# A change to a kernel

A Trainium2 kernel in Tile for eight cores. Each change is traced through the code before it is run; then its result is given, and at the end why.

## The inputs

From the reference program:

~~~python
kernel_name = 'mk_recurrent_d1_jaxref_r4_7fe1a6'
~~~

The reference program's inputs, by name, type and shape, before any split over the cores:

~~~text
L0_attn_u: bfloat16 [8, 1024, 256]
L0_attn_in_proj_w: bfloat16 [1156, 256]
L0_attn_conv_w: bfloat16 [640, 4]
L0_attn_conv_b: bfloat16 [640]
L0_attn_dt_bias: bfloat16 [4]
L0_attn_A_log: bfloat16 [4]
L0_attn_D: bfloat16 [4]
L0_attn_rms_w: bfloat16 [512]
L0_attn_out_w: bfloat16 [256, 512]
L0_ffn_gate_w: bfloat16 [16, 256]
L0_ffn_w_gate: bfloat16 [16, 256, 128]
L0_ffn_w_up: bfloat16 [16, 256, 128]
L0_ffn_w_down: bfloat16 [16, 128, 256]
L0_ffn_ws_gate: bfloat16 [256, 128]
L0_ffn_ws_up: bfloat16 [256, 128]
L0_ffn_ws_down: bfloat16 [128, 256]
~~~

## The kernel

This version passes the check below. Lines that stand in the diff are not repeated here, as marked.

~~~python
import concourse.bass as bass
import concourse.tile as tile
from concourse import mybir
from concourse.libnrt import (
    PhysicalAddress,
    get_dma_mask_from_physical,
    logical_to_physical_core_id,
)
AF = mybir.ActivationFunctionType
OP = mybir.AluOpType
BF = mybir.dt.bfloat16
F32 = mybir.dt.float32
I32 = mybir.dt.int32
U32 = mybir.dt.uint32
AX = mybir.AxisListType
ET = mybir.EngineType
L = 1024
H = 256
# ... lines 19 to 25 stand in the diff
    nc = tc.nc
    out = outs[0]
    u = ins["L0_attn_u"]
    V, S, G, T = nc.vector, nc.scalar, nc.gpsimd, nc.tensor
    order = mybir.DependencyInfo(mybir.DependencyClass.NoSync, mybir.DependencyReason.DATA)
    def after(inst, dep):
        tc.add_manual_dep(inst.ins, dep.ins.name, order, reason="engine order")
    with (
# ... lines 34 to 39 stand in the diff
        def mm():
# ... lines 41 to 72 stand in the diff
            for i, nm in enumerate(("w_gate", "w_up")):
                nc.sync.dma_start(out=W[:, 0:E, i, k * 128 : (k + 1) * 128], in_=ins["L0_ffn_" + nm][:, k * 128 : (k + 1) * 128, :].rearrange("e p m -> p e m"))
        nc.sync.dma_start(out=W[:, 0:E, 2], in_=ins["L0_ffn_w_down"][:].rearrange("e p h -> p e h"))
        ident = cp.tile([128, 128], BF, name="ident")
        tri = cp.tile([128, 128], BF, name="tri")
# ... lines 78 to 98 stand in the diff
            V.bn_stats(out=st[:, c, :], in_=x[:, c, :])
# ... lines 100 to 109 stand in the diff
            for q in range(2):
                ps = tpb()
                for hh in range(2):
                    for c in range(4):
                        T.transpose(ps[:, (hh * 4 + c) * 128 : (hh * 4 + c + 1) * 128], src[:, q * 4 + c, hh * 128 : (hh + 1) * 128], ident[:])
                copy(out=dst[:, :, q * 512 : (q + 1) * 512], in_=ps[:].rearrange("p (a b) -> p a b", a=2))
        gdT = cp.tile([128, 2, 20], BF, name="gdT")
        ps = tpb()
        for hh in range(2):
            T.transpose(ps[:, hh * 20 : hh * 20 + 20], small[:, hh * 128 : (hh + 1) * 128], ident[0:20, 0:20])
        S.copy(out=gdT[:], in_=ps[:, 0:40].rearrange("p (a b) -> p a b", a=2))
        transpose_tokens(x, xT, S.copy)
        WT = cp.tile([128, 2, 1152], BF, name="WT")
        for e0, ne in ((5, 4), (4, 1), (0, 4)):
            ps = tpb()
            for hh in range(2):
                for e in range(ne):
                    T.transpose(ps[:, (hh * ne + e) * 128 : (hh * ne + e + 1) * 128], winp[:, e0 + e, hh * 128 : (hh + 1) * 128], ident[:])
            S.copy(out=WT[:, :, e0 * 128 : (e0 + ne) * 128], in_=ps[:, 0 : 256 * ne].rearrange("p (a b) -> p a b", a=2))
        sgps = mm()
        for hh in range(2):
            T.matmul(sgps[:, 0:16], lhsT=ones[:], rhs=gdT[:, hh, 0:16], start=(hh == 0), stop=(hh == 1))
        sgw = cp.tile([128, E], F32, name="sgw")
        S.copy(out=sgw[:], in_=sgps[:, 0:16])
        lps = mm()
        for c in range(8):
            for hh in range(2):
                T.matmul(lps[:, c * E : (c + 1) * E], lhsT=xT[:, hh, c * 128 : (c + 1) * 128], rhs=gdT[:, hh, 0:16], start=(hh == 0), stop=(hh == 1))
        lg = cp.tile([128, 8, E], F32, name="lg")
        V.tensor_tensor(out=lg[:], in0=sgw[:, None, :].broadcast_to([128, 8, E]), in1=nmean[:, :, None].broadcast_to([128, 8, E]), op=OP.mult)
        V.tensor_tensor(out=lg[:], in0=lg[:], in1=lps[:, 0:128].rearrange("p (c e) -> p c e", c=8), op=OP.add)
        mx = cp.tile([128, 8, 8], F32, name="mx")
        ix = cp.tile([128, 8, 8], U32, name="ix")
        for c in range(8):
            V.max(out=mx[:, c, :], in_=lg[:, c, :])
            V.max_index(out=ix[:, c, :], in_max=mx[:, c, :], in_values=lg[:, c, :])
        ixf = cp.tile([128, 8, 2], F32, name="ixf")
        V.tensor_copy(out=ixf[:], in_=ix[:, :, 0:2])
        oh = cp.tile([128, 2, 8, E], BF, name="oh")
        for k in range(2):
            V.tensor_tensor(out=oh[:, k], in0=ioe[:, None, :].broadcast_to([128, 8, E]), in1=ixf[:, :, k : k + 1].broadcast_to([128, 8, E]), op=OP.is_equal)
        msk = cp.tile([128, 8, E], BF, name="msk")
        V.tensor_tensor(out=msk[:], in0=oh[:, 0], in1=oh[:, 1], op=OP.add)
        rps = mm()
        T.matmul(rps[:, 0:128], lhsT=slt[:], rhs=msk[:].rearrange("p c e -> p (c e)"), start=True, stop=False, skip_group_check=True)
        for c in range(7):
            T.matmul(rps[:, (c + 1) * E : 128].rearrange("p (c e) -> p c e", e=E), lhsT=ones[:], rhs=msk[:, c : c + 1, :].broadcast_to([128, 7 - c, E]), start=False, stop=(c == 6), skip_group_check=True)
        nps = mm()
        for c in range(8):
            T.matmul(nps[:, 0:E], lhsT=ones[:], rhs=msk[:, c, :], start=(c == 0), stop=(c == 7))
        nbi = cp.tile([128, E], I32, name="nbi")
        V.tensor_scalar(out=nbi[:], in0=nps[:, 0:E], scalar1=127.0, scalar2=None, op0=OP.add)
        V.tensor_single_scalar(out=nbi[:], in_=nbi[:], scalar=7, op=OP.arith_shift_right)
        nbf = cp.tile([128, E], F32, name="nbf")
        V.tensor_copy(out=nbf[:], in_=nbi[:])
        one16 = cp.tile([128, E], F32, name="one16")
        V.memset(one16[:], 1.0)
        incl = cp.tile([128, E], F32, name="incl")
        V.tensor_tensor_scan(out=incl[:], data0=one16[:], data1=nbf[:], initial=0.0, op0=OP.mult, op1=OP.add)
        offs = cp.tile([128, E], F32, name="offs")
        V.tensor_tensor(out=offs[:], in0=incl[:], in1=nbf[:], op=OP.subtract)
        V.tensor_scalar(out=offs[:], in0=offs[:], scalar1=128.0, scalar2=None, op0=OP.mult)
        rk = cp.tile([128, 8, E], F32, name="rk")
        V.tensor_tensor(out=rk[:], in0=rps[:, 0:128].rearrange("p (c e) -> p c e", c=8), in1=offs[:, None, :].broadcast_to([128, 8, E]), op=OP.add)
        rk2 = cp.tile([128, 2, 8, E], F32, name="rk2")
        V.tensor_tensor(out=rk2[:], in0=oh[:], in1=rk[:, None].broadcast_to([128, 2, 8, E]), op=OP.mult)
        posf = cp.tile([128, 2, 8], F32, name="posf")
        V.reduce_sum(out=posf[:], in_=rk2[:], axis=AX.X)
        pos = cp.tile([128, 2, 8], I32, name="pos")
        V.tensor_copy(out=pos[:], in_=posf[:])
        cmp = cp.tile([1, 32, E], F32, name="cmp")
        V.tensor_tensor(out=cmp[:], in0=incl[0:1, None, :].broadcast_to([1, 32, E]), in1=iob[:, :, None].broadcast_to([1, 32, E]), op=OP.is_le)
        bxf = cp.tile([1, 32], F32, name="bxf")
        V.reduce_sum(out=bxf[:], in_=cmp[:], axis=AX.X)
        bx = cp.tile([1, 32], I32, name="bx")
        V.tensor_copy(out=bx[:], in_=bxf[:])
        for c in range(8):
            V.tensor_scalar(out=xn[:, c, :], in0=x[:, c, :], scalar1=nmean[:, c : c + 1], scalar2=rstd[:, c : c + 1], op0=OP.add, op1=OP.mult)
        transpose_tokens(xn, xnT, V.tensor_copy)
        dps = mm()
        for c in range(8):
            for hh in range(2):
                T.matmul(dps[:, c * NH : (c + 1) * NH], lhsT=xnT[:, hh, c * 128 : (c + 1) * 128], rhs=gdT[:, hh, 16:20], start=(hh == 0), stop=(hh == 1))
        dtr = cp.tile([128, 8, NH], F32, name="dtr")
        V.tensor_tensor(out=dtr[:], in0=dps[:, 0:32].rearrange("p (c h) -> p c h", c=8), in1=hv[:, None, 0, :].broadcast_to([128, 8, NH]), op=OP.add)
        sp_i = S.activation(dtr[:], dtr[:], AF.Softplus)
        ea = cp.tile([128, NH], F32, name="ea")
# ... lines 197 to 231 stand in the diff
        V.tensor_scalar(out=sg[:], in0=sg[:], scalar1=-87.0, scalar2=None, op0=OP.max)
        last_exp = S.activation(sg[:], sg[:], AF.Exp, scale=-1.0)
        V.tensor_scalar(out=sg[:], in0=sg[:], scalar1=1.0, scalar2=None, op0=OP.add)
        V.reciprocal(out=sg[:], in_=sg[:])
        ssum = cp.tile([128, 8], F32, name="ssum")
        V.tensor_tensor(out=ssum[:], in0=sg[:, :, 0], in1=sg[:, :, 1], op=OP.add)
        V.tensor_scalar(out=ssum[:], in0=ssum[:], scalar1=1e-20, scalar2=None, op0=OP.add)
        V.reciprocal(out=ssum[:], in_=ssum[:])
        rw = cp.tile([128, 8, 2], F32, name="rw")
        V.tensor_tensor(out=rw[:], in0=sg[:], in1=ssum[:, :, None].broadcast_to([128, 8, 2]), op=OP.mult)
# ... lines 242 to 252 stand in the diff
                if c + k > 0:
                    tc.declare_no_dep(i.ins, group="sc", reason="distinct rows")
                tc.add_to_no_dep_group("sc", i.ins)
        _, regs = nc.values_load_multi_w_load_instructions(bx[0:1, 0:NB], engines=[ET.PE], min_val=0, max_val=E, skip_runtime_bounds_check_because="a count over 16 experts")
        def expert_group(b0):
            n = min(4, NB - b0)
            xb = xp.tile([128, 4, H], BF, name="xb")
            nc.sync.dma_start(out=xb[:, 0:n, :], in_=xs[b0 * 128 : (b0 + n) * 128, :].rearrange("(b p) h -> p b h", p=128))
            eob = xp.tile([128, 4, H], BF, name="eob")
            tp = tpb()
            for hh in range(2):
                for b in range(n):
                    T.transpose(tp[:, (hh * 4 + b) * 128 : (hh * 4 + b + 1) * 128], xb[:, b, hh * 128 : (hh + 1) * 128], ident[:])
            xt = wp.tile([128, 2, 4, 128], BF, name="xt")
            V.tensor_copy(out=xt[:, :, 0:n, :], in_=tp[:].rearrange("p (a b i) -> p a b i", a=2, b=4)[:, :, 0:n, :])
            gu = (mm(), mm())
            for b in range(n):
                for w in range(2):
                    for hh in range(2):
                        T.matmul(gu[w][:, b * 128 : (b + 1) * 128], lhsT=W[:, bass.ds(regs[b0 + b], 1), w, hh * 128 : (hh + 1) * 128].rearrange("p o m -> p (o m)"), rhs=xt[:, hh, b, :], start=(hh == 0), stop=(hh == 1))
            a = wp.tile([128, 512], BF, name="a")
            after(S.activation(a[:, 0 : n * 128], gu[0][:, 0 : n * 128], AF.Silu), last_exp)
            am = wp.tile([128, 512], BF, name="am")
            V.tensor_tensor(out=am[:, 0 : n * 128], in0=a[:, 0 : n * 128], in1=gu[1][:, 0 : n * 128], op=OP.mult)
            for b in range(0, n, 2):
                m = min(2, n - b)
                o = mm()
                for j in range(m):
# ... lines 281 to 295 stand in the diff
        CT0 = cp.tile([128, L], BF, name="CT0")
        G.memset(CT0[64:128, :], 0.0)
        ash = cp.tile([128, L], BF, name="ash")
        def project(q):
            sl = slice(q * 512, (q + 1) * 512)
            for e in (4, 0, 1, 2, 3):
# ... lines 302 to 308 stand in the diff
                after(S.activation(xc[:, e, sl], ps[:], AF.Silu, bias=cbT[:, e : e + 1]), last_exp)
            nc.sync.dma_start(out=CT0[0:64, sl], in_=xc[64:128, 4, sl])
            for h in range(NH):
                ps = mm()
                for hh in range(2):
                    T.matmul(ps[:], lhsT=WT[:, hh, h * 128 : (h + 1) * 128], rhs=xnT[:, hh, sl], start=(hh == 0), stop=(hh == 1))
                after(S.activation(zt[:, h, sl], ps[:], AF.Tanh, scale=0.5), last_exp)
        def shared(q):
            sl = slice(q * 512, (q + 1) * 512)
            gu = (mm(), mm())
            for w in range(2):
                for hh in range(2):
                    T.matmul(gu[w][:], lhsT=W[:, E, w, hh * 128 : (hh + 1) * 128], rhs=xnT[:, hh, sl], start=(hh == 0), stop=(hh == 1))
            a = wp.tile([128, 512], BF, name="a")
            after(S.activation(a[:], gu[0][:], AF.Silu), last_exp)
            V.tensor_tensor(out=ash[:, sl], in0=a[:], in1=gu[1][:], op=OP.mult)
        s_all = cp.tile([128, 8, H], BF, name="s_all")
        rr = cp.tile([128, 8], F32, name="rr")
# ... lines 327 to 349 stand in the diff
            yp = mm()
            for h in range(NH):
                o = yp[:, h * 128 : (h + 1) * 128]
# ... lines 353 to 410 stand in the diff
                    lg0 = arm.logical
                    base = lg0 - lg0 % 8
                    phys = [logical_to_physical_core_id(base + r, arm.node_id_4, trn_type="TRN2") for r in range(8)]
                    masks = [get_dma_mask_from_physical(phys[r], phys[0]) for r in range(8)]
                    if lg0 % 8 == 0:
# ... lines 416 to 424 stand in the diff
~~~

## The check

Each version is built for the chip and then run in the instruction-level simulator with its race detector on. The run must end, and the outputs must be finite and agree with the reference within bounds. A version can fail by a data race, a semaphore race, a deadlock, NaN or inf, wrong values, a read of memory that it has not written, or a refusal by the build. The simulator fills memory that was never written with NaN and refuses most reads of bytes that still belong to an earlier tile. Tile gives a tile its slot at its first write; tiles of one tag take their slots in the order in which the code first writes them, while other ready work may be reordered; a deadlock over slots is found when the kernel is built.

## Change 1, to the kernel above

~~~diff
--- before.py
+++ after.py
@@ -19,7 +19,7 @@
 NH = 4
 E = 16
 NB = 31
-PIECES = [(0, 3), (3, 6), (6, 8)]
+PIECES = [(0, 2), (2, 4), (4, 6), (6, 8)]
 def input_shard_spec():
     return {"L0_attn_u": (("core_a", "core_b", "hbm"), None, None)}
 def kernel(tc, ins, outs):
@@ -34,6 +34,8 @@
         tc.tile_pool(name="const", bufs=1) as cp,
         tc.tile_pool(name="work", bufs=2) as wp,
         tc.tile_pool(name="xp", bufs=3) as xp,
+        tc.tile_pool(name="rp", bufs=1) as rp,
+        tc.tile_pool(name="xbp", bufs=3) as xbp,
         tc.tile_pool(name="ps", bufs=6, space=bass.MemoryType.PSUM) as pp,
         tc.tile_pool(name="pst", bufs=2, space=bass.MemoryType.PSUM) as pt,
     ):
@@ -41,32 +43,39 @@
             return pp.tile([128, 512], F32, name="mm")
         def tpb():
             return pt.tile([128, 1024], BF, name="tpb")
+        wi = ins["L0_attn_in_proj_w"]
         x = cp.tile([128, 8, H], BF, name="x")
+        small = cp.tile([20, H], BF, name="small")
+        cw = cp.tile([128, 5, 4], BF, name="cw")
+        hv = cp.tile([128, 3, NH], BF, name="hv")
+        winp = cp.tile([128, 9, H], BF, name="winp")
+        cbT = cp.tile([128, 5], BF, name="cbT")
+        ow = cp.tile([128, 2, 512], BF, name="ow")
+        rmsw = cp.tile([128, 4], BF, name="rmsw")
+        W = cp.tile([128, E + 1, 3, 256], BF, name="W")
         for c in range(0, 8, 2):
-            nc.sync.dma_start(
+            (nc.sync, nc.scalar)[c // 2 % 2].dma_start(
                 out=x[:, c : c + 2, :],
                 in_=u[0, c * 128 : (c + 2) * 128, :].rearrange("(c p) h -> p c h", p=128),
             )
-        wi = ins["L0_attn_in_proj_w"]
-        small = cp.tile([20, H], BF, name="small")
         nc.scalar.dma_start(out=small[0:16, :], in_=ins["L0_ffn_gate_w"][:, :])
-        nc.scalar.dma_start(out=small[16:20, :], in_=wi[1152:1156, :])
-        cw = cp.tile([128, 5, 4], BF, name="cw")
+        nc.sync.dma_start(out=small[16:20, :], in_=wi[1152:1156, :])
         nc.scalar.dma_start(out=cw[:], in_=ins["L0_attn_conv_w"][:, :].rearrange("(e p) k -> p e k", p=128))
-        hv = cp.tile([128, 3, NH], BF, name="hv")
-        nc.scalar.dma_start(out=hv[:, 0, :], in_=ins["L0_attn_dt_bias"][:].partition_broadcast(128))
-        nc.scalar.dma_start(out=hv[:, 1, :], in_=ins["L0_attn_A_log"][:].partition_broadcast(128))
-        nc.scalar.dma_start(out=hv[:, 2, :], in_=ins["L0_attn_D"][:].partition_broadcast(128))
-        winp = cp.tile([128, 9, H], BF, name="winp")
-        nc.sync.dma_start(out=winp[:], in_=wi[0:1152, :].rearrange("(e p) h -> p e h", p=128))
-        cbT = cp.tile([128, 5], BF, name="cbT")
+        xs = nc.dram_tensor("xs", [NB * 128, H], BF)
+        eo = nc.dram_tensor("eo", [NB * 128, H], BF)
+        zz = cp.tile([128, H], BF, name="zz")
+        V.memset(zz[:].bitcast(U32), 0)
+        for b in range(0, NB, 8):
+            n = min(8, NB - b)
+            nc.scalar.dma_start(out=xs[b * 128 : (b + n) * 128, :].rearrange("(b p) h -> p b h", p=128), in_=zz[:, None, :].broadcast_to([128, n, H]))
+        nc.sync.dma_start(out=winp[:, 4:9, :], in_=wi[512:1152, :].rearrange("(e p) h -> p e h", p=128))
+        nc.sync.dma_start(out=winp[:, 0:4, :], in_=wi[0:512, :].rearrange("(e p) h -> p e h", p=128))
+        for i, nm in enumerate(("dt_bias", "A_log", "D")):
+            nc.sync.dma_start(out=hv[:, i, :], in_=ins["L0_attn_" + nm][:].partition_broadcast(128))
         nc.sync.dma_start(out=cbT[:], in_=ins["L0_attn_conv_b"][:].rearrange("(e p) -> p e", p=128))
-        ow = cp.tile([128, 2, 512], BF, name="ow")
+        nc.sync.dma_start(out=rmsw[:], in_=ins["L0_attn_rms_w"][:].rearrange("(c p) -> p c", p=128))
         nc.sync.dma_start(out=ow[:], in_=ins["L0_attn_out_w"][:, :].rearrange("(o p) c -> p o c", p=128))
-        rmsw = cp.tile([128, 4], BF, name="rmsw")
-        nc.sync.dma_start(out=rmsw[:], in_=ins["L0_attn_rms_w"][:].rearrange("(c p) -> p c", p=128))
-        W = cp.tile([128, E + 1, 3, 256], BF, name="W")
-        for i, (nm, sh) in enumerate((("w_gate", "ws_gate"), ("w_up", "ws_up"))):
+        for i, sh in enumerate(("ws_gate", "ws_up")):
             nc.sync.dma_start(out=W[:, E, i].rearrange("p (k m) -> p k m", k=2), in_=ins["L0_ffn_" + sh][:, :].rearrange("(k p) m -> p k m", p=128))
         nc.sync.dma_start(out=W[:, E, 2], in_=ins["L0_ffn_ws_down"][:, :])
         for k in range(2):
@@ -78,21 +87,33 @@
         ustr = cp.tile([128, 128], BF, name="ustr")
         slt = cp.tile([128, 128], BF, name="slt")
         ones = cp.tile([128, 128], BF, name="ones")
+        nones = cp.tile([128, 128], BF, name="nones")
         V.memset(ones[:], 1.0)
+        V.memset(nones[:], -1.0)
         G.affine_select(out=ident[:], in_=ones[:], pattern=[[-1, 128]], compare_op=OP.is_equal, fill=0.0, base=0, channel_multiplier=1)
+        ioe = cp.tile([128, E], F32, name="ioe")
+        G.iota(ioe[:], pattern=[[1, E]], base=0, channel_multiplier=0, allow_small_or_imprecise_dtypes=True)
+        iob = cp.tile([1, 32], F32, name="iob")
+        G.iota(iob[:], pattern=[[1, 32]], base=0, channel_multiplier=0, allow_small_or_imprecise_dtypes=True)
+        G.affine_select(out=slt[:], in_=ones[:], pattern=[[1, 128]], compare_op=OP.is_gt, fill=0.0, base=0, channel_multiplier=-1)
         G.affine_select(out=tri[:], in_=ones[:], pattern=[[1, 128]], compare_op=OP.is_ge, fill=0.0, base=0, channel_multiplier=-1)
         G.affine_select(out=ustr[:], in_=ones[:], pattern=[[-1, 128]], compare_op=OP.is_gt, fill=0.0, base=0, channel_multiplier=1)
-        G.affine_select(out=slt[:], in_=ones[:], pattern=[[1, 128]], compare_op=OP.is_gt, fill=0.0, base=0, channel_multiplier=-1)
+        nbig = cp.tile([128, 128], BF, name="nbig")
+        V.tensor_scalar(out=nbig[:], in0=ident[:], scalar1=-32768.0, scalar2=None, op0=OP.mult)
+        hm = cp.tile([128, 8], F32, name="hm")
+        V.memset(hm[:], -0.5)
+        eps5 = cp.tile([128, 1], F32, name="eps5")
+        V.memset(eps5[:], 1e-5)
+        m32 = cp.tile([128, 32], BF, name="m32")
+        V.memset(m32[:], 0.0)
+        for part in range(3):
+            G.affine_select(out=m32[part * 32 : part * 32 + 32, :], in_=nones[part * 32 : part * 32 + 32, 0:32], pattern=[[-1, 32]], compare_op=OP.is_equal, fill=0.0, base=0, channel_multiplier=1)
+        maskn = rp.tile([128, 4096], BF, name="r8b")
+        G.tensor_copy(out=maskn[:].rearrange("p (a i) -> p a i", i=128), in_=m32[:, :, None].broadcast_to([128, 32, 128]))
         dg = cp.tile([128, 20, 128], BF, name="dg")
         G.affine_select(out=dg[:], in_=cw[:].rearrange("p e k -> p (e k)")[:, :, None].broadcast_to([128, 20, 128]), pattern=[[0, 20], [-1, 128]], compare_op=OP.is_equal, fill=0.0, base=0, channel_multiplier=1)
         DI = cp.tile([128, NH, 128], BF, name="DI")
         G.affine_select(out=DI[:], in_=hv[:, 2, :, None].broadcast_to([128, NH, 128]), pattern=[[0, NH], [-1, 128]], compare_op=OP.is_equal, fill=0.0, base=0, channel_multiplier=1)
-        ioe = cp.tile([128, E], F32, name="ioe")
-        G.iota(ioe[:], pattern=[[1, E]], base=0, channel_multiplier=0, allow_small_or_imprecise_dtypes=True)
-        iob = cp.tile([1, 32], F32, name="iob")
-        G.iota(iob[:], pattern=[[1, 32]], base=0, channel_multiplier=0, allow_small_or_imprecise_dtypes=True)
-        hm = cp.tile([128, 8], F32, name="hm")
-        V.memset(hm[:], -0.5)
         st = cp.tile([128, 8, 6], F32, name="st")
         mv = cp.tile([128, 8, 2], F32, name="mv")
         for c in range(8):
@@ -100,10 +121,10 @@
             V.bn_aggr(out=mv[:, c, :], in_=st[:, c, :])
         rstd = cp.tile([128, 8], F32, name="rstd")
         nmean = cp.tile([128, 8], F32, name="nmean")
-        V.tensor_scalar(out=rstd[:], in0=mv[:, :, 1], scalar1=1e-5, scalar2=None, op0=OP.add)
-        G.tensor_tensor(out=rstd[:], in0=rstd[:], in1=hm[:], op=OP.pow)
+        S.activation(rstd[:], mv[:, :, 1], AF.Sqrt, bias=eps5[:])
+        V.reciprocal(out=rstd[:], in_=rstd[:])
         V.tensor_scalar(out=nmean[:], in0=mv[:, :, 0], scalar1=-1.0, scalar2=None, op0=OP.mult)
-        xT = cp.tile([128, 2, L], BF, name="xT")
+        xT = rp.tile([128, 2048], BF, name="r4")[:].rearrange("p (a b) -> p a b", a=2)
         xn = cp.tile([128, 8, H], BF, name="xn")
         xnT = cp.tile([128, 2, L], BF, name="xnT")
         def transpose_tokens(src, dst, copy):
@@ -197,35 +218,42 @@
         after(S.activation(ea[:], hv[:, 1, :], AF.Exp), sp_i)
         dta = cp.tile([128, 8, NH], F32, name="dta")
         V.tensor_tensor(out=dta[:], in0=dtr[:], in1=ea[:, None, :].broadcast_to([128, 8, NH]), op=OP.mult)
-        V.tensor_scalar(out=dta[:], in0=dta[:], scalar1=-1.0, scalar2=-1e4, op0=OP.mult, op1=OP.max)
-        dap = cp.tile([128, 2, 8, NH], BF, name="dap")
-        V.tensor_copy(out=dap[:, 0], in_=dta[:])
-        V.tensor_tensor(out=dap[:, 1], in0=dta[:], in1=dap[:, 0], op=OP.subtract)
+        V.tensor_scalar(out=dta[:], in0=dta[:], scalar1=-1.0, scalar2=-110.0, op0=OP.mult, op1=OP.max)
+        dap = cp.tile([128, 2, 3, 32], BF, name="dap")
+        V.tensor_copy(out=dap[:, 0], in_=dta[:].rearrange("p c h -> p (c h)")[:, None, :].broadcast_to([128, 3, 32]))
+        V.tensor_tensor(out=dap[:, 1], in0=dta[:].rearrange("p c h -> p (c h)")[:, None, :].broadcast_to([128, 3, 32]), in1=dap[:, 0], op=OP.subtract)
+        ctp = mm()
+        for part in range(2):
+            T.matmul(ctp[0:96, 0:128], lhsT=dap[:, part].rearrange("p a b -> p (a b)"), rhs=tri[:], start=(part == 0), stop=(part == 1))
         cps = mm()
-        for i, w in enumerate((tri, ustr, ones)):
+        for i, w in enumerate((ustr, ones)):
             for part in range(2):
-                T.matmul(cps[:, i * 32 : (i + 1) * 32], lhsT=w[:], rhs=dap[:, part].rearrange("p c h -> p (c h)"), start=(part == 0), stop=(part == 1))
-        dec = cp.tile([128, 3, 8, NH], F32, name="dec")
-        S.activation(dec[:].rearrange("p a c h -> p (a c h)"), cps[:, 0:96], AF.Exp)
-        ecb16 = cp.tile([128, 32], BF, name="ecb16")
-        V.tensor_copy(out=ecb16[:], in_=dec[:, 0].rearrange("p c h -> p (c h)"))
-        ps = tpb()
-        T.transpose(ps[0:32, 0:128], ecb16[:], ident[:])
+                T.matmul(cps[:, i * 32 : (i + 1) * 32], lhsT=w[:], rhs=dap[:, part, 0], start=(part == 0), stop=(part == 1))
+        R = cp.tile([128, 128], BF, name="R")
+        V.memset(R[96:128, :], 0.0)
+        r1 = cp.tile([96, 128], F32, name="r1")
+        V.tensor_copy(out=R[0:96, :], in_=ctp[0:96, 0:128])
+        V.tensor_tensor(out=r1[:], in0=ctp[0:96, 0:128], in1=R[0:96, :], op=OP.subtract)
+        for p0 in (32, 64):
+            V.tensor_copy(out=R[p0 : p0 + 32, :], in_=r1[p0 : p0 + 32, :])
+        V.tensor_tensor(out=R[64:96, :], in0=r1[64:96, :], in1=R[64:96, :], op=OP.subtract)
+        Rm = rp.tile([128, 4096], BF, name="r8a")
+        Lm = cp.tile([128, 8, NH, 128], BF, name="Lm")
+        for q in range(2):
+            V.tensor_tensor(out=Rm[:, q * 2048 : (q + 1) * 2048].rearrange("p (a i) -> p a i", i=128), in0=maskn[:, q * 2048 : (q + 1) * 2048].rearrange("p (a i) -> p a i", i=128), in1=R[:, None, :].broadcast_to([128, 16, 128]), op=OP.mult)
+        dec = cp.tile([128, 2, 8, NH], F32, name="dec")
+        S.activation(dec[:].rearrange("p a c h -> p (a c h)"), cps[:, 0:64], AF.Exp)
         ecT = cp.tile([32, 128], BF, name="ecT")
-        V.tensor_copy(out=ecT[:], in_=ps[0:32, 0:128])
+        S.activation(ecT[:], ctp[0:32, 0:128], AF.Exp)
         ecd = nc.dram_tensor("ecd", [32, 128], BF)
         nc.sync.dma_start(out=ecd[:, :], in_=ecT[:])
         ecb = cp.tile([128, 8, NH, 128], BF, name="ecb")
         nc.sync.dma_start(out=ecb[:].rearrange("p c h i -> p (c h i)"), in_=ecd[:, :].flatten().partition_broadcast(128))
-        Lm = cp.tile([128, 8, NH, 128], BF, name="Lm")
-        last_exp = None
-        for c in range(8):
-            ts = wp.tile([128, 2, NH, 128], BF, name="ts")
-            for part in range(2):
-                G.affine_select(out=ts[:, part], in_=dap[:, part, c, :, None].broadcast_to([128, NH, 128]), pattern=[[0, NH], [1, 128]], compare_op=OP.is_ge, fill=0.0, base=0, channel_multiplier=-1)
+        for c in range(8):
             ps = mm()
-            for part in range(2):
-                T.matmul(ps[:], lhsT=ustr[:], rhs=ts[:, part].rearrange("p h i -> p (h i)"), start=(part == 0), stop=(part == 1))
+            T.matmul(ps[:], lhsT=nones[:], rhs=Rm[:, c * 512 : (c + 1) * 512], start=True, stop=False)
+            T.matmul(ps[:], lhsT=R[:], rhs=maskn[:, c * 512 : (c + 1) * 512], start=False, stop=False)
+            T.matmul(ps[:].rearrange("p (h i) -> p h i", h=NH), lhsT=nbig[:], rhs=ustr[:, None, :].broadcast_to([128, NH, 128]), start=False, stop=True)
             last_exp = S.activation(Lm[:, c].rearrange("p h i -> p (h i)"), ps[:], AF.Exp)
         sg = cp.tile([128, 8, 2], F32, name="sg")
         V.tensor_tensor(out=sg[:], in0=mx[:, :, 0:2], in1=rstd[:, :, None].broadcast_to([128, 8, 2]), op=OP.mult)
@@ -240,13 +268,6 @@
         rw = cp.tile([128, 8, 2], F32, name="rw")
         V.tensor_tensor(out=rw[:], in0=sg[:], in1=ssum[:, :, None].broadcast_to([128, 8, 2]), op=OP.mult)
         V.tensor_scalar(out=rw[:], in0=rw[:], scalar1=2.5, scalar2=None, op0=OP.mult)
-        xs = nc.dram_tensor("xs", [NB * 128, H], BF)
-        eo = nc.dram_tensor("eo", [NB * 128, H], BF)
-        zz = cp.tile([128, H], BF, name="zz")
-        V.memset(zz[:].bitcast(U32), 0)
-        for b in range(0, NB, 8):
-            n = min(8, NB - b)
-            nc.sync.dma_start(out=xs[b * 128 : (b + n) * 128, :].rearrange("(b p) h -> p b h", p=128), in_=zz[:, None, :].broadcast_to([128, n, H]))
         for c in range(8):
             for k in range(2):
                 i = G.indirect_dma_start(out=xs[:, :], out_offset=bass.IndirectOffsetOnAxis(ap=pos[:, k, c : c + 1], axis=0), in_=xn[:, c, :], in_offset=None)
@@ -281,15 +302,13 @@
                     T.matmul(o[:, j * H : (j + 1) * H], lhsT=am[:, (b + j) * 128 : (b + j + 1) * 128], rhs=W[:, bass.ds(regs[b0 + b + j], 1), 2, :].rearrange("p o m -> p (o m)"), start=True, stop=True)
                 S.copy(out=eob[:, b : b + m, :].rearrange("p a b -> p (a b)"), in_=o[:, 0 : m * H])
             nc.sync.dma_start(out=eo[b0 * 128 : (b0 + n) * 128, :].rearrange("(b p) h -> p b h", p=128), in_=eob[:, 0:n, :])
-        for b0 in range(0, NB, 4):
-            expert_group(b0)
         owT = cp.tile([128, 4, H], BF, name="owT")
         ps = tpb()
         for ct in range(4):
             for o in range(2):
                 T.transpose(ps[:, (ct * 2 + o) * 128 : (ct * 2 + o + 1) * 128], ow[:, o, ct * 128 : (ct + 1) * 128], ident[:])
         V.tensor_tensor(out=owT[:], in0=ps[:].rearrange("p (a b) -> p a b", a=4), in1=rmsw[:, :, None].broadcast_to([128, 4, H]), op=OP.mult)
-        zt = cp.tile([128, NH, L], BF, name="zt")
+        zt = rp.tile([128, 4096], BF, name="r8b")[:].rearrange("p (h i) -> p h i", h=NH)
         pj = cp.tile([128, 5, L + 3], BF, name="pj")
         xc = cp.tile([128, 5, L], BF, name="xc")
         G.memset(pj[:, :, 0:3], 0.0)
@@ -302,7 +321,7 @@
                 ps = mm()
                 for hh in range(2):
                     T.matmul(ps[:], lhsT=WT[:, hh, 512 + e * 128 : 640 + e * 128], rhs=xnT[:, hh, sl], start=(hh == 0), stop=(hh == 1))
-                V.tensor_copy(out=pj[:, e, 3 + q * 512 : 3 + (q + 1) * 512], in_=ps[:])
+                (S.copy if e % 2 else V.tensor_copy)(out=pj[:, e, 3 + q * 512 : 3 + (q + 1) * 512], in_=ps[:])
                 ps = mm()
                 for k in range(4):
                     T.matmul(ps[:], lhsT=dg[:, e * 4 + k, :], rhs=pj[:, e, q * 512 + k : q * 512 + k + 512], start=(k == 0), stop=(k == 3))
@@ -327,23 +346,39 @@
         BwZ, Ss = [], []
         for i in range(2):
             BwZ.append(cp.tile([128, NH, 128], BF, name=f"BwZ{i}"))
+            G.memset(BwZ[i][:, :, 0:64], 0.0)
+        for i in range(7):
             Ss.append(cp.tile([128, NH, 128], BF, name=f"S{i}"))
-            G.memset(BwZ[i][:, :, 0:64], 0.0)
-        state = [None]
-        def scan(c):
-            Sst = state[0]
+        XBs = {}
+        def state(c):
             sl = slice(c * 128, (c + 1) * 128)
             ps = tpb()
             for e in range(5):
                 T.transpose(ps[:, e * 128 : (e + 1) * 128], xc[:, e, sl], ident[:])
-            XB = wp.tile([128, 5, 128], BF, name="XB")
+            XB = xbp.tile([128, 5, 128], BF, name="XB")
+            XBs[c] = XB
             V.tensor_copy(out=XB[:].rearrange("p a b -> p (a b)"), in_=ps[:, 0:640])
+            if c == 7:
+                return
+            bw = BwZ[c % 2]
+            G.tensor_tensor(out=bw[:, :, 64:128], in0=XB[:, 4, None, 0:64].broadcast_to([128, NH, 64]), in1=dec[:, 0, c, :, None].broadcast_to([128, NH, 64]), op=OP.mult)
+            sp = mm()
+            for h in range(NH):
+                T.matmul(sp[:, h * 128 : (h + 1) * 128], lhsT=bw[:, h, :], rhs=XB[:, h, :], start=True, stop=True)
+            if c == 0:
+                V.tensor_copy(out=Ss[c][:].rearrange("p a b -> p (a b)"), in_=sp[:])
+            else:
+                for h in range(NH):
+                    V.scalar_tensor_tensor(out=Ss[c][:, h, :], in0=Ss[c - 1][:, h, :], scalar=dec[:, 1, c, h : h + 1], in1=sp[:, h * 128 : (h + 1) * 128], op0=OP.mult, op1=OP.add)
+        def output(c):
+            XB = XBs[c]
+            sl = slice(c * 128, (c + 1) * 128)
             cb = mm()
             T.matmul(cb[:, 0:128], lhsT=xc[:, 4, sl], rhs=CT0[:, sl], start=True, stop=True)
-            CBm = wp.tile([128, 128], BF, name="CBm")
-            V.tensor_tensor(out=CBm[:], in0=cb[:, 0:128], in1=tri[:], op=OP.mult)
+            CB = wp.tile([128, 128], BF, name="CB")
+            S.copy(out=CB[:], in_=cb[:, 0:128])
             M = wp.tile([128, NH, 128], BF, name="M")
-            V.tensor_tensor(out=M[:], in0=Lm[:, c], in1=CBm[:, None, :].broadcast_to([128, NH, 128]), op=OP.mult)
+            V.tensor_tensor(out=M[:], in0=Lm[:, c], in1=CB[:, None, :].broadcast_to([128, NH, 128]), op=OP.mult)
             if c > 0:
                 CeT = wp.tile([128, NH, 128], BF, name="CeT")
                 V.tensor_tensor(out=CeT[:], in0=ecb[:, c], in1=xc[:, 4, None, sl].broadcast_to([128, NH, 128]), op=OP.mult)
@@ -353,58 +388,50 @@
                 T.matmul(o, lhsT=XB[:, h, :], rhs=DI[:, h, :], start=True, stop=False)
                 T.matmul(o, lhsT=XB[:, h, :], rhs=M[:, h, :], start=False, stop=(c == 0))
                 if c > 0:
-                    T.matmul(o, lhsT=Sst[:, h, :], rhs=CeT[:, h, :], start=False, stop=True)
-            if c < 7:
-                bw = BwZ[c % 2]
-                G.tensor_tensor(out=bw[:, :, 64:128], in0=XB[:, 4, None, 0:64].broadcast_to([128, NH, 64]), in1=dec[:, 1, c, :, None].broadcast_to([128, NH, 64]), op=OP.mult)
-                sp = mm()
-                for h in range(NH):
-                    T.matmul(sp[:, h * 128 : (h + 1) * 128], lhsT=bw[:, h, :], rhs=XB[:, h, :], start=True, stop=True)
-                Sn = Ss[c % 2]
-                if c == 0:
-                    V.tensor_copy(out=Sn[:].rearrange("p a b -> p (a b)"), in_=sp[:])
-                else:
-                    for h in range(NH):
-                        V.scalar_tensor_tensor(out=Sn[:, h, :], in0=Sst[:, h, :], scalar=dec[:, 2, c, h : h + 1], in1=sp[:, h * 128 : (h + 1) * 128], op0=OP.mult, op1=OP.add)
-                state[0] = Sn
+                    T.matmul(o, lhsT=Ss[c - 1][:, h, :], rhs=CeT[:, h, :], start=False, stop=True)
             yg = wp.tile([128, NH, 128], BF, name="yg")
             V.scalar_tensor_tensor(out=yg[:], in0=zt[:, :, sl], scalar=1.0, in1=yp[:].rearrange("p (h i) -> p h i", h=NH), op0=OP.add, op1=OP.mult)
             y2 = wp.tile([128, NH, 128], BF, name="y2")
             S.activation(y2[:].rearrange("p h i -> p (h i)"), yp[:], AF.Square)
             so = mm()
             for h in range(NH):
+                T.matmul(so[:, H : H + 1], lhsT=y2[:, h, :], rhs=ones[:, 0:1], start=(h == 0), stop=(h == 3))
+            for h in range(NH):
                 T.matmul(so[:, 0:H], lhsT=yg[:, h, :], rhs=owT[:, h, :], start=(h == 0), stop=(h == 3))
-            for h in range(NH):
-                T.matmul(so[:, H : H + 1], lhsT=y2[:, h, :], rhs=ones[:, 0:1], start=(h == 0), stop=(h == 3))
             V.tensor_scalar(out=rr[:, c : c + 1], in0=so[:, H : H + 1], scalar1=4.0 / 512, scalar2=4e-5, op0=OP.mult, op1=OP.add)
             G.tensor_tensor(out=rr[:, c : c + 1], in0=rr[:, c : c + 1], in1=hm[:, c : c + 1], op=OP.pow)
             S.activation(s_all[:, c, :], so[:, 0:H], AF.Copy, scale=rr[:, c : c + 1])
         project(0)
-        for c in range(4):
-            scan(c)
         project(1)
-        for c in range(4, 8):
-            scan(c)
         shared(0)
         shared(1)
+        for b0 in range(0, NB, 4):
+            expert_group(b0)
+        state(0)
+        for c in range(8):
+            if c < 7:
+                state(c + 1)
+            output(c)
+        dw = cp.tile([128, 16, 128], BF, name="dw")
+        G.affine_select(out=dw[:], in_=rw[:].rearrange("p c k -> p (c k)")[:, :, None].broadcast_to([128, 16, 128]), pattern=[[0, 16], [-1, 128]], compare_op=OP.is_equal, fill=0.0, base=0, channel_multiplier=1)
+        mineall = rp.tile([128, 2048], BF, name="r4")[:].rearrange("p (c h) -> p c h", h=H)
         pcs = []
         for i, (a, b) in enumerate(PIECES):
             n = b - a
-            pcs.append((cp.tile([128, n, H], BF, name=f"mine{i}"), cp.tile([128, 7, n * H], BF, name=f"every{i}")))
-        ye = cp.tile([128, 8, 2, H], BF, name="ye")
+            pcs.append((mineall[:, a:b, :], cp.tile([128, 7, n * H], BF, name=f"every{i}")))
+        ye = rp.tile([128, 4096], BF, name="r8a")[:].rearrange("p (c k h) -> p c k h", c=8, k=2)
         with tc.collective(replica_groups=[list(range(8))], shared_outs=[p[1][:] for p in pcs], sems=len(PIECES)) as cc:
             for i, (a, b) in enumerate(PIECES):
                 mine, every = pcs[i]
                 for c in range(a, b):
                     for k in range(2):
                         G.indirect_dma_start(out=ye[:, c, k, :], out_offset=None, in_=eo[:, :], in_offset=bass.IndirectOffsetOnAxis(ap=pos[:, k, c : c + 1], axis=0))
-                    sh = mm()
-                    T.matmul(sh[:, 0:H], lhsT=ash[:, c * 128 : (c + 1) * 128], rhs=W[:, E, 2, :], start=True, stop=True)
-                    f = wp.tile([128, H], F32, name="f")
-                    V.scalar_tensor_tensor(out=f[:], in0=ye[:, c, 0, :], scalar=rw[:, c, 0:1], in1=sh[:, 0:H], op0=OP.mult, op1=OP.add)
-                    V.scalar_tensor_tensor(out=f[:], in0=ye[:, c, 1, :], scalar=rw[:, c, 1:2], in1=f[:], op0=OP.mult, op1=OP.add)
-                    gg = wp.tile([128, H], F32, name="gg")
-                    S.activation(gg[:], f[:], AF.Silu)
+                    f = mm()
+                    T.matmul(f[:, 0:H], lhsT=dw[:, 2 * c, :], rhs=ye[:, c, 0, :], start=True, stop=False)
+                    T.matmul(f[:, 0:H], lhsT=dw[:, 2 * c + 1, :], rhs=ye[:, c, 1, :], start=False, stop=False)
+                    T.matmul(f[:, 0:H], lhsT=ash[:, c * 128 : (c + 1) * 128], rhs=W[:, E, 2, :], start=False, stop=True)
+                    gg = wp.tile([128, H], BF, name="gg")
+                    S.activation(gg[:], f[:, 0:H], AF.Silu)
                     V.tensor_tensor(out=gg[:], in0=gg[:], in1=s_all[:, c, :], op=OP.mult)
                     V.tensor_tensor(out=mine[:, c - a, :], in0=gg[:], in1=x[:, c, :], op=OP.add)
                 for arm in tc.SwitchCoreId([ET.Pool, ET.SP], n=128):
@@ -416,9 +443,9 @@
                         if i == 0:
                             cc.wait_entry_barrier(synchronizes=[p[1][:] for p in pcs])
                         cc.wait_inc(cc.sems[i], sum(bin(m).count("1") for m in masks[1:]), acquire=[every[:]])
-                        nc.sync.dma_start(out=out[0, a * 128 : b * 128, :].rearrange("(c p) h -> p c h", p=128), in_=mine[:])
+                        nc.sync.dma_start(out=out[0, a * 128 : b * 128, :].rearrange("(c p) h -> p c h", p=128), in_=mine)
                         for r in range(1, 8):
                             nc.sync.dma_start(out=out[r, a * 128 : b * 128, :].rearrange("(c p) h -> p c h", p=128), in_=every[:, r - 1, :].rearrange("p (c h) -> p c h", h=H))
                     else:
                         pa = PhysicalAddress.from_phys(phys[0])
-                        cc.remote_dma(every[:, lg0 % 8 - 1, :], mine[:].rearrange("p c h -> p (c h)"), remote_sem=cc.sems[i], pid=pa.pnc, routing_id=pa.rid, dma_engine_mask=masks[lg0 % 8])
+                        cc.remote_dma(every[:, lg0 % 8 - 1, :], mine.rearrange("p c h -> p (c h)"), remote_sem=cc.sems[i], pid=pa.pnc, routing_id=pa.rid, dma_engine_mask=masks[lg0 % 8])
~~~

### Trace

1. The hunks in order.
 - PIECES: three pieces become four of two chunks each, which sets `every{i}`, `sems` and the arms.
 - Pools: `rp` (bufs=1) and `xbp` (bufs=3).
 - Loads: tiles created first, queues changed, `xs` zeroing moved up to the scalar queue.
 - Constants: `nones`, `nbig`, `eps5`, `m32`, `maskn` (r8b).
 - `rstd` through Sqrt and reciprocal; `xT` in r4.
 - Decay: `dap` [128,2,3,32], `ctp`, `R`, `r1`, `Rm` (r8a), `dec` with two planes, `Lm` from three matmuls.
 - Expert groups move after `project` and `shared`; `zt` in r8b; some copies go to ScalarE.
 - `scan` splits into `state` and `output`; `Ss` has seven tiles.
 - Tail: `dw`, `mineall` (r4), `ye` (r8a), combination in PSUM `f`, AP `mine`.

2. Space. Does SBUF still fit? Bytes per partition, each tile rounded to 32.
 - Loaded inputs `x` through `W`: 37536; `zz` and seven 128-square constants: 39840.
 - `ioe`, `iob`, `hm`, `eps5`, `m32`: 40160; `dg`, `DI`: 46304; statistics: 46624; `xn`, `xnT`: 54816; `gdT`, `WT`: 59520.
 - Router tiles through `bx` (`cmp` alone 2048): 65728; `dtr`, `ea`, `dta`, `dap`: 66400; `R`, `r1`: 67168; `Lm`, `dec`, `ecT`, `ecb`: 84064; `sg`, `ssum`, `rw`: 84224.
 - `owT`, `pj` 10272, `xc` 10240: 106784; `CT0`, `ash`, `s_all`, `rr`: 115008; `BwZ`, `Ss` (7168): 124224; `dw` 4096 and `every` 28672: 156992.
 - `wp` 2 x 8960: 174912; `xp` 3 x 4096: 187200; `rp` 8192+8192+4096: 207680; `xbp` 3840: 211520.
 The Trainium skill's SBUF page puts about 208 KiB as usable, about 212,800 bytes here. About 1,300 bytes remain. Against the old version the net growth is only 672 bytes. This relies on tiles of one `name` sharing a slot, as `mm()` with `name="mm"` already does. PSUM stays 6+2 banks.

3. Shared slots. Can `rp` with one buffer deadlock? First writes run r8b: `maskn` then `zt`; r8a: `Rm` then `ye`; r4: `xT` then `mineall`. The last readers of `maskn` are the Lm matmuls, written before `project`. They need `R`, `Rm` and mm slots whose first writes precede those of `project`. Tanh into `zt` waits on those matmuls and on `last_exp`, and neither depends on `zt`. `Rm` ends with the same matmuls, before `ye`. `xT` ends at `lps`. No cycle.

4. Masks. Who writes every byte of `m32`? `V.memset(m32[:], 0.0)` covers all rows, then three selects put -1 where `p - a == 0` in rows 0:32, 32:64, 64:96. This takes the channel count from each instruction's start partition; the printed lines do not define it, and the Trainium skill does not say for this op. With that reading, `maskn[p,a,i]` is -1 where p%32 == a and p < 96, else 0. An absolute count would leave parts 1 and 2 zero and cost precision only, since row block 0 carries the high part.

5. Cumulative sums. `ctp[0:96, 0:128]` is dap^T times `tri`, with `tri[p,i]` = 1 for p <= i; the row is c*4+h, repeated three times. K=128, M=96 and N=128 fit one bank. `R[0:96]` takes the bf16 high part and `r1` the residual. Rows 32:64 become bf16(r1). Rows 64:96 first become bf16(r1), then `r1[64:96] - R[64:96]`, the low part. Is any row unwritten when `R` is used whole? `V.memset(R[96:128, :], 0.0)` covers the rest. Both SBUF operands start at 64, one quadrant; the subtraction from `ctp` has only one PSUM input.

6. `Lm` for c=0, 3 and 7 uses columns 0:512, 1536:2048, 3584:4096, which are a = 4c..4c+3, so (c,h). First matmul: nones against Rm gives -1 x -1 x sum of parts, +cum[i]. Second: R against maskn gives -cum[j]. Third: `nbig` gives -32768 where `ustr[j,i]`, that is j > i. For i >= j the exponent is cum[i]-cum[j], which equals the old sum over j < p <= i.

7. Could the masked half overflow Exp? There cum[i]-cum[j] is positive. The new floor `scalar2=-110.0` limits it to 127 x 110 = 13970, so the sum is at most -18798 and Exp gives 0. With the old -1e4 it would have overflowed; the floor closes it. exp(-110) is already 0 in fp32, so values do not change. Three bf16 parts hold about 24 bits.

8. Index renaming. `dec` planes are now 0 = ustr and 1 = ones. The readers use `dec[:, 0, c, ...]` and `dec[:, 1, c, h : h + 1]`, as required. In `cps` each group finishes before the next start; the PSUM page says the start clears bits and not data. `ecT` is Exp of `ctp[0:32]`, the same rows as before. `M` dropped `tri`, and the zeros of `Lm` now do that work. `CB` is finite and all 128 columns are written.

9. State and output. Before `output(0)`, `state(0)` and `state(1)` have run; before `output(3)`, `state(4)`; before `output(7)`, nothing new. XB(c) and XB(c+1) are live, and three buffers hold them. `output(c)` reads `Ss[c - 1]`, 0..6, and seven tiles exist; `state(7)` returns after writing XB. BwZ alternates, and its zero half is memset once per tile. In `so`, the one-column group finishes before the start of 0:H, whose bank clear leaves the data. This closes.

10. Normalisation. Sqrt of var plus eps5, then VectorE reciprocal, is the old power. ScalarE error is tiny against bf16. `hm` is still written for `rr`.

11. Scatter. Is zeroing still ordered before the scatters? `zz` is memset before its DMAs, and those precede the indirect writes in the code on the same `xs`; the no-dependence group names only the scatters. n is 8, 8, 8, 7 = 31 blocks.

12. Experts moved later: `regs` are loaded beforehand on PE from `bx`; `project` and `shared` do not touch them. `eo` is written before the gathers read it. Silu's manual edges point back to `last_exp`, whose inputs are router values, so no loop.

13. Tail. `dw[:, 2*c + k, :]` is diag(rw[:, c, k]), flattened "c k". Three matmuls into `f[:, 0:H]` run start, middle, stop, giving the old sum plus the shared term; bf16 weights cost about 0.4 per cent at most. ScalarE reads PSUM, which is legal. The F32-to-bf16 select is new on GpSimd; neither operand is in PSUM.

14. Collective. `sems=len(PIECES)` gives four, and each piece waits on its own `cc.sems[i]` with the same popcount. `mineall[:, a:b, :]` merges c and h contiguously, so [128,512] matches `every[:, r, :]` of 2*256. Later pieces write disjoint columns of `mineall` while earlier sends read. The arm's middle lines are left out and unchanged.

15. Weighing: no certain fault is found. The riskiest accesses are the reused r8a and r8b slots and the exponent of the masked half; the former close with the Lm matmuls preceding `project`, the latter with `scalar2=-110.0`. Remaining doubt lies in the margin of about 1,300 bytes and the channel numbering of the three partial selects. The forecast is a pass.

Verdict before the run: it passes the check (chance of passing: 80 in 100).

### Result

The version passed the check.

## Why change 1 passed

A near version produced NaN or inf:

~~~text
concourse.bass_interp.WorkerFailure: Worker process crashed during simulation: 1 (exit code 1), 2 (exit code 1), 3 (exit code 1), 4 (exit code 1), 5 (exit code 1), 6 (exit code 1), 7 (exit code 1), 8 (exit code 1)
Worker 1 raised bass_rust.NonfiniteError: xs has 59904 nan elements, 45.703125%
(The other workers' errors are in this exception's `raised`, and on stderr.)
~~~

From that version to this one:

~~~diff
--- before.py
+++ after.py
@@ -62,4 +62,11 @@
         nc.sync.dma_start(out=small[16:20, :], in_=wi[1152:1156, :])
         nc.scalar.dma_start(out=cw[:], in_=ins["L0_attn_conv_w"][:, :].rearrange("(e p) k -> p e k", p=128))
+        xs = nc.dram_tensor("xs", [NB * 128, H], BF)
+        eo = nc.dram_tensor("eo", [NB * 128, H], BF)
+        zz = cp.tile([128, H], BF, name="zz")
+        V.memset(zz[:].bitcast(U32), 0)
+        for b in range(0, NB, 8):
+            n = min(8, NB - b)
+            nc.scalar.dma_start(out=xs[b * 128 : (b + n) * 128, :].rearrange("(b p) h -> p b h", p=128), in_=zz[:, None, :].broadcast_to([128, n, H]))
         nc.sync.dma_start(out=winp[:, 4:9, :], in_=wi[512:1152, :].rearrange("(e p) h -> p e h", p=128))
         nc.sync.dma_start(out=winp[:, 0:4, :], in_=wi[0:512, :].rearrange("(e p) h -> p e h", p=128))
@@ -262,6 +269,4 @@
         V.tensor_tensor(out=rw[:], in0=sg[:], in1=ssum[:, :, None].broadcast_to([128, 8, 2]), op=OP.mult)
         V.tensor_scalar(out=rw[:], in0=rw[:], scalar1=2.5, scalar2=None, op0=OP.mult)
-        xs = nc.dram_tensor("xs", [NB * 128, H], BF)
-        eo = nc.dram_tensor("eo", [NB * 128, H], BF)
         for c in range(8):
             for k in range(2):
~~~

The place that could most easily break is the padding of `xs`. The tensor has `NB * 128` = 3968 rows, but the scatters write only 8 x 2 x 128 = 2048, because `offs` rounds each expert up to whole blocks. The other 1920 rows get bytes only from the `zz` DMAs, and `expert_group` loads every block.

The near version lacks `zz`, its `V.memset(zz[:].bitcast(U32), 0)` and the loop `for b in range(0, NB, 8)`. Its message, "xs has 59904 nan elements, 45.703125%", fits: 59904 / 0.45703125 = 131072 = 512 x 256, one four-block load, with 59904 / 256 = 234 whole rows unwritten. The message does not name the group, but the only read of `xs` in the code is `in_=xs[b0 * 128 : (b0 + n) * 128, :]`.

Here the loop writes 8 + 8 + 8 + 7 = 31 blocks, all of `xs`. Its lines stand before the scatters, and group "sc" exempts only scatters from each other, so zeroing stays first. The change moved these lines from after `rw` to the start and onto `nc.scalar`; both places precede the scatters.

The rule is that in the simulator a bf16 DRAM tensor such as `xs` reads as NaN where it was never written. It comes from the check's statement and the message. `eo` needs no zeros: the groups write all 31 blocks.

The trace in hindsight. Step 11 came nearest: it ordered the zeroing before the scatters and counted 31 blocks. It did not say that 1920 padding rows depend on those zeros, and step 15 named the r8a and r8b slots and the masked exponent as riskiest instead. One remark is wrong: step 14 says that the arm's middle lines are left out, but only the diff omits them. The kernel above prints them, from `lg0 = arm.logical` to `if lg0 % 8 == 0:`, and they are unchanged. The sums recount: 211520 bytes, about 1,300 left, 672 growth, 13970 and -18798.

Step 4 rested on a reading of channel numbering that the printed lines do not define; its absolute-count case is not run. The result settles that the build accepts the space and the shared slots, and that values meet the check. It settles nothing about the chip, such as Pool's hand-over of `m32` from the selects starting at 32 and 64 to the copy into `maskn` by other cores.

To carry over. When a change moves or drops the zeroing of a scattered DRAM buffer, compare the rows that the scatter writes with the rows that later block loads read, and check that the zeroing covers the rest and precedes the scatter.
